# A change to a kernel

A Trainium2 kernel in Tile for eight cores. Each change is traced through the code before it is run; then its result is given, and at the end why.

## The inputs

From the reference program:

~~~python
kernel_name = 'mk_seq_preln_d2_jaxref_r8_9781be'
~~~

The reference program's inputs, by name, type and shape, before any split over the cores:

~~~text
L0_attn_x: bfloat16 [8, 256, 128]
L0_attn_Wqa: bfloat16 [128, 64]
L0_attn_Wqb: bfloat16 [64, 128]
L0_attn_Wkva: bfloat16 [128, 32]
L0_attn_Wkvb: bfloat16 [32, 64]
L0_attn_Wout: bfloat16 [128, 128]
L0_attn_bout: bfloat16 [128]
L0_ffn_W1: bfloat16 [8, 128, 512]
L0_ffn_b1: bfloat16 [8, 512]
L0_ffn_W2: bfloat16 [8, 512, 128]
L0_ffn_b2: bfloat16 [8, 128]
L0_ffn_gate_W: bfloat16 [128, 8]
L0_ffn_shared_W: bfloat16 [128, 128]
L0_ffn_shared_b: bfloat16 [128]
L0_ffn_gamma: bfloat16 [128]
L0_ffn_beta: bfloat16 [128]
L1_attn_norm_w: bfloat16 [128]
L1_attn_Wq: bfloat16 [128, 128]
L1_attn_Wk: bfloat16 [128, 128]
L1_attn_Wv: bfloat16 [128, 128]
L1_attn_Wo: bfloat16 [128, 128]
L1_attn_Wu: bfloat16 [128, 128]
L1_ffn_gate_w: bfloat16 [128, 8]
L1_ffn_gate_b: bfloat16 [8]
L1_ffn_w1: bfloat16 [8, 128, 512]
L1_ffn_b1: bfloat16 [8, 512]
L1_ffn_w2: bfloat16 [8, 512, 128]
L1_ffn_b2: bfloat16 [8, 128]
~~~

## The kernel

This version passes the check below. Parts that the changes do not touch are left out, as marked.

~~~python
import numpy as np
import ml_dtypes
from contextlib import ExitStack
import concourse.bass as bass
import concourse.tile as tile
from concourse import mybir
F32 = mybir.dt.float32
BF = mybir.dt.bfloat16
ALU = mybir.AluOpType
AF = mybir.ActivationFunctionType
AX = mybir.AxisListType
P = 128
def input_shard_spec():
    return {"L0_attn_x": (("core_a", "core_b", "hbm"), None, None)}
def _const_bf():
    i = np.arange(P)
    maskq = np.where(i[None, :] > i[:, None], -30000.0, 0.0)
    same = (i[:, None] // 32) == (i[None, :] // 32)
    cum = (same & (i[:, None] <= i[None, :])).astype(float)
    seg = ((i[:, None] // 32) == np.arange(4)[None, :]) / 32.0
    blk = ((i[:, None] // 8) == np.arange(16)[None, :]).astype(float)
    blk = np.repeat(blk[:, :, None], 9, axis=2).reshape(P, 144)
# ... lines 23 to 50 left out
def kernel(tc, ins, outs):
    nc = tc.nc
    V, S, G, T, SY = nc.vector, nc.scalar, nc.gpsimd, nc.tensor, nc.sync
    ET = mybir.EngineType
# ... lines 55 to 61 left out
    es = ExitStack()
    with tc.tile_pool(name="sb", bufs=1) as sb, tc.tile_pool(name="wk", bufs=2) as wk, es:
        made = {}
        def st(shape, dt, name):
            if name not in made:
                made[name] = sb.tile(shape, dt, name=name)
            return made[name]
# ... lines 69 to 73 left out
        def phase(**tags):
            close_phase()
            ph_["n"] += 1
            ph_["stack"] = ExitStack()
            ph_["ps"] = ph_["stack"].enter_context(
                tc.tile_pool(name=f"ps{ph_['n']}", bufs=1, space=bass.MemoryType.PSUM, reuse_waits="tile"))
            ph_["tags"] = tags
        def bank(name, tag="b", dt=F32):
            return ph_["ps"].tile([P, 512 if dt == F32 else 1024], dt, name=name, tag=tag, bufs=ph_["tags"][tag])
        es.enter_context(tc.manual_schedule(engines={ET.Activation, ET.PE, ET.DVE}))
        es.callback(close_phase)
        phase(b=8)
        x0 = st([P, 2, P], BF, "x0")
# ... lines 87 to 109 left out
        W1, W2, B2 = [], [], []
# ... lines 111 to 116 left out
        nw = st([P, 1], BF, "nw")
# ... lines 118 to 136 left out
        def c_(k):
            a, b = co[k]
            return cb[:, a:b]
# ... lines 140 to 143 left out
        G.affine_select(out=identt[:], in_=onesb[:], pattern=[[-1, P]], compare_op=ALU.is_equal, fill=0.0,
                        base=0, channel_multiplier=1)
        ident = identt[:]
        keep = st([P, P], BF, "keep")
        negj = st([P, P], BF, "negj")
        V.memset(negj[:], -1.0 / P)
        epst = st([P, 2], F32, "epst")
        V.memset(epst[:, 0:1], 1e-5)
        V.memset(epst[:, 1:2], 1e-11)
        eps5, eps11 = epst[:, 0:1], epst[:, 1:2]
        S.preload_act_table_set("natural_log_exp_and_others")
        def stats_a(x, i, name):
            mv = st([P, 2, 2], F32, name + "mv")
            b6 = wk.tile([P, 6], F32, name=f"{name}b6{i}", tag="b6", bufs=4)
            V.bn_stats(out=b6[:], in_=x[:, i, :])
            V.bn_aggr(out=mv[:, i, :], in_=b6[:])
            return mv
        def rsqrt(mv, i, name, scale=1.0, bias=None):
            rs = st([P, 2], F32, name + "rs")
            ln_ = wk.tile([P, 1], F32, name=f"{name}ln{i}", tag="ln_", bufs=4)
            S.activation(out=ln_[:], in_=mv[:, i, 1:2], func=AF.Ln, scale=scale, bias=eps5 if bias is None else bias)
            S.activation(out=rs[:, i:i + 1], in_=ln_[:], func=AF.Exp, scale=-0.5)
            return rs
        def warm(n, tag="b"):
            ph_["w"] = ph_.get("w", 0) + 1
            d = bank(f"warm{ph_['w']}", tag)
            for _ in range(n):
                T.matmul(d[:], lhsT=ident, rhs=W1[0][:, 0, :], start=True, stop=True, skip_group_check=True)
        def transposes(name, srcs, tag="b"):
            pt = bank(name, tag, BF)
            for k, s_ in enumerate(srcs):
                T.transpose(out=pt[:, k * P:(k + 1) * P], in_=s_, identity=ident)
            return pt
# ... lines 177 to 185 left out
        G.affine_select(out=keep[:], in_=onesb[:], pattern=[[1, P]], compare_op=ALU.is_ge, fill=0.0,
                        base=0, channel_multiplier=-1)
        keep64 = st([P, 64], BF, "keep64")
# ... lines 189 to 192 left out
        mv0 = [stats_a(x0, i, "a") for i in range(2)][0]
        S.copy(out=xT[:], in_=pxt[:, 0:256])
# ... lines 195 to 204 left out
        G.tensor_copy(out=qd, in_=q4)
        G.tensor_copy(out=wc[64:96, 128:160].rearrange("p (g d) -> p g d", g=4), in_=k4[:, :, :, 0])
        G.tensor_copy(out=wc[64:96, 320:352].rearrange("p (g d) -> p g d", g=4), in_=k4[:, :, :, 1])
        V.tensor_copy(out=wah[:], in_=pw[:, 0:96])
        V.tensor_copy(out=qsd[:, :, :, 0::2], in_=q4[:, :, :, 1::2])
        V.tensor_tensor(out=wal[:], in0=pw[:, 0:96], in1=wah[:], op=ALU.subtract)
        V.tensor_copy(out=qsd[:, :, :, 1::2], in_=q4[:, :, :, 0::2])
        V.tensor_copy(out=ksd[:, :, 0::2], in_=k4[:, :, 1::2, 0])
        V.tensor_copy(out=ksd[:, :, 1::2], in_=k4[:, :, 0::2, 0])
        pqa = bank("pqa")
        T.matmul(pqa[0:96, 0:256], lhsT=wah[:], rhs=xT[:], start=True, stop=False)
        T.matmul(pqa[0:96, 0:256], lhsT=wal[:], rhs=xT[:], start=False, stop=True)
        for i in range(2):
            rs0 = rsqrt(mv0, i, "a")
        qah = st([96, 256], BF, "qah")
        qal = st([96, 256], BF, "qal")
        V.tensor_copy(out=qah[:], in_=pqa[0:96, 0:256])
        V.tensor_tensor(out=qal[:], in0=pqa[0:96, 0:256], in1=qah[:], op=ALU.subtract)
        cst = st([P, 2, 16], F32, "cst")
        rot = st([P, 2, 2, 160], F32, "rot")
# ... lines 225 to 281 left out
        def attn0(check):
# ... lines 283 to 287 left out
            def scores(u):
                p, g = u
                s2 = bank(f"s{p}{g}", "s")
                r = slice(32 * g, 32 * g + 32)
                if p < 2:
                    T.matmul(s2[:], lhsT=kT[r, 0:P], rhs=qT[r, 2 * p:2 * p + 2, :].rearrange("p j t -> p (j t)"),
                             start=True, stop=True)
                else:
                    T.matmul(s2[:], lhsT=kT[r, P:256], rhs=qT[r, :, P:256], start=True, stop=True)
                pT = pTs[u] = wk.tile([P, 512], BF, name=f"pT{p}{g}", tag="pT", bufs=12)
                S.activation(out=pT[:], in_=s2[:], func=AF.Exp, scale=float(8 ** -0.5))
                if p < 2:
                    v_ = pT[:].rearrange("p (j i t) -> p j i t", j=2, i=2)[:, :, 0, :]
                else:
                    v_ = pT[:].rearrange("p (j t) -> p j t", j=4)
                masks[u] = (v_, 2 if p < 2 else 4)
            def mask(u):
                v_, n = masks[u]
                kp = keep[:].unsqueeze(1).to_broadcast([P, n, P])
                if check:
                    V.tensor_tensor(out=v_, in0=v_, in1=kp, op=ALU.mult)
                else:
                    V.scalar_tensor_tensor(out=v_, in0=v_, scalar=1e30, in1=kp, op0=ALU.min, op1=ALU.mult)
            def values(u):
                p, g = u
                pT = pTs[u]
                first = u == (0, 0)
                for jj in range(2 if p < 2 else 4):
                    h = 4 * g + jj + (2 * p if p < 2 else 0)
                    if p < 2:
                        b = 2 * jj * P
                        T.matmul(o_ps[0][:, h, :], lhsT=pT[:, b:b + P], rhs=vau[:, 0, g, :],
                                 start=first and jj == 0, stop=True, skip_group_check=True)
                        T.matmul(o_ps[1][:, h, :], lhsT=pT[:, b + P:b + 256], rhs=vau[:, 0, g, :],
                                 start=first and jj == 0, stop=False, skip_group_check=True)
                    else:
                        T.matmul(o_ps[1][:, h, :], lhsT=pT[:, jj * P:(jj + 1) * P], rhs=vau[:, 1, g, :],
                                 start=False, stop=True, skip_group_check=True)
# ... lines 326 to 328 left out
            px = [None, None]
            mv = [None]
            def finish(i):
                V.reciprocal(out=rsum[:, i, :], in_=o_ps[i][:, :, 8])
                V.tensor_tensor(out=ob[:, i, :].rearrange("p (h d) -> p h d", d=8), in0=o_ps[i][:, :, 0:8],
                                in1=rsum[:, i, :].unsqueeze(2).to_broadcast([P, 16, 8]), op=ALU.mult)
            def project(i):
                pt = transposes(f"pot{i}", [ob[:, i, :]], "s")
                (V.tensor_copy if i else S.copy)(out=oT[:, i, :], in_=pt[:, 0:P])
                px[i] = bank(f"px{i}", "s")
                T.matmul(px[i][:, 0:P], lhsT=oT[:, i, :], rhs=wout[:], start=True, stop=True)
            def residual(i):
                V.tensor_tensor(out=x1[:, i, :], in0=px[i][:, 0:P], in1=xp[:, i, :], op=ALU.add)
            U = units
            for k in range(6):
                scores(U[k])
            for k in range(0, 12, 2):
                mask(U[k])
                if k == 8:
                    finish(0)
                mask(U[k + 1])
                values(U[k])
                values(U[k + 1])
                if k + 6 < 12:
                    scores(U[k + 6])
                    scores(U[k + 7])
                if k == 8:
                    project(0)
            residual(0)
            mv = stats_a(x1, 0, "f0")
            finish(1)
            project(1)
            return mv, residual
        def sums_ok():
            rsum = made["rsum"]
            ok = st([P, 2, 32], F32, "ok")
            rs_ = rsum[:].rearrange("p i h -> p (i h)")
            V.tensor_scalar(out=ok[:, 0], in0=rs_, scalar1=1e-30, scalar2=None, op0=ALU.is_gt)
            V.scalar_tensor_tensor(out=ok[:, 1], in0=rs_, scalar=1e30, in1=ok[:, 0], op0=ALU.is_lt, op1=ALU.mult)
            okb = st([P, 1], BF, "okb")
            V.tensor_reduce(out=okb[:], in_=ok[:, 1], axis=AX.X, op=ALU.min)
            return okb
# ... lines 371 to 395 left out
        def ffn_front(l, x, gate_w, mv, residual, fill, after_gate):
# ... lines 397 to 401 left out
            rs = st([P, 2], F32, f"f{l}rs")
            def evict(dst, pt, i):
                if l == 0:
                    V.tensor_copy(out=dst[:, i * P:(i + 1) * P], in_=pt[:, 0:P])
                else:
                    V.tensor_copy(out=dst[:].rearrange("p (q m) -> p q m", q=2)[:, :, 64 * i:64 * i + 64],
                                  in_=pt[:, 0:P].rearrange("p (m q) -> p q m", q=2))
            def norm(i):
                m_, r_ = mv[:, i, 0:1], rs[:, i:i + 1]
                V.tensor_scalar(out=hh[:, i, :], in0=x[:, i, :], scalar1=m_, scalar2=r_, op0=ALU.subtract, op1=ALU.mult)
                G.tensor_scalar(out=hf[:, i, :], in0=x[:, i, :], scalar1=m_, scalar2=r_, op0=ALU.subtract, op1=ALU.mult)
                G.tensor_tensor(out=hl[:, i, :], in0=hf[:, i, :], in1=hh[:, i, :], op=ALU.subtract)
            rsqrt(mv, 0, f"f{l}")
            norm(0)
            residual(1)
            phase(y=2, h=5, m=1)
            stats_a(x, 1, f"f{l}")
            rsqrt(mv, 1, f"f{l}")
            if l == 0:
                S.preload_act_table_set("gelu_and_others")
            evict(hT, transposes(f"ph{l}0", [hh[:, 0, :]], "y"), 0)
            norm(1)
            fill()
            evict(hT, transposes(f"ph{l}1", [hh[:, 1, :]], "y"), 1)
            early = [ffn_w1(l, hT, 0)]
            for i in range(2):
                evict(hlT, transposes(f"pl{l}{i}", [hl[:, i, :]], "y"), i)
            top = st([P, 2, 8], F32, f"top{l}")
            lgs = st([P, 2, 8], F32, f"lgs{l}")
# ... lines 431 to 445 left out
        def ffn_w1(l, hT, e, mid=None):
            hs = [wk.tile([P, 2, 256], BF, name=f"hE{l}{e}{a}", tag="hE", bufs=8) for a in range(2)]
            pHs = [None, None]
            def mm(a):
                pHs[a] = bank(f"pH{l}{e}{a}", "h")
                for k in range(2):
                    c = 2 * a + k
                    T.matmul(pHs[a][:, k * 256:(k + 1) * 256], lhsT=W1[l][:, e, c * P:(c + 1) * P], rhs=hT[:], start=True, stop=True)
            def act(a):
                for k in range(2):
                    b = b1T[:, l, 4 * e + 2 * a + k:4 * e + 2 * a + k + 1]
                    o = pHs[a][:, k * 256:(k + 1) * 256]
                    if l == 0 or a == 0 or e < 3:
                        S.activation(out=hs[a][:, k, :], in_=o, func=AF.Gelu if l == 0 else AF.Relu, bias=b)
                    else:
                        V.tensor_scalar(out=hs[a][:, k, :], in0=o, scalar1=b, scalar2=0.0, op0=ALU.add, op1=ALU.max)
            mm(0)
            mm(1)
            act(0)
            if mid is not None:
                mid()
            act(1)
            return hs
        def ffn_w2(l, e, hs, comb, acc, dst):
            for i in range(2):
                py = bank(f"py{l}{e}{i}", "y")
                for c in range(4):
                    T.matmul(py[:, 0:P], lhsT=hs[c // 2][:, c % 2, i * P:(i + 1) * P], rhs=W2[l][:, e, c, :],
                             start=(c == 0), stop=(c == 3))
                V.scalar_tensor_tensor(out=dst[:, i, :], in0=py[:, 0:P], scalar=comb[:, i, e:e + 1],
                                       in1=acc[:, i, :], op0=ALU.mult, op1=ALU.add)
        def ffn_experts(l, hT, early, comb, first, acc, dst, hooks):
            hs = list(early)
            for e in range(8):
                ffn_w2(l, e, hs[e], comb, first if e == 0 else acc, dst if e == 7 else acc)
                if len(hs) < 8:
                    hs.append(ffn_w1(l, hT, len(hs)))
                for h in hooks.get(e, ()):
                    h()
        def b2_hooks(l, comb, acc):
            cbf = st([P, 2, 8], BF, f"cbf{l}")
            cT = st([8, 256], BF, f"cT{l}")
            t = {}
            def a():
                V.tensor_copy(out=cbf[:], in_=comb[:])
# ... lines 491 to 493 left out
                    T.transpose(out=t["p"][0:8, i * P:(i + 1) * P], in_=cbf[:, i, :], identity=ident)
            def c():
                V.tensor_copy(out=cT[:], in_=t["p"][0:8, 0:256])
                t["b"] = bank(f"pb{l}", "m")
                for i in range(2):
                    T.matmul(t["b"][:, i * P:(i + 1) * P], lhsT=cT[:, i * P:(i + 1) * P], rhs=B2[l][:], start=True, stop=True)
            def d():
                V.tensor_tensor(out=acc[:], in0=acc[:], in1=t["b"][:, 0:256].rearrange("p (i d) -> p i d", i=2), op=ALU.add)
            return {0: [a], 1: [b], 2: [c], 3: [d]}
        def ffn0(mv, residual, first):
            def fill():
                if first:
                    pb1 = bank("pb1", "h", BF)
                    for l in range(2):
                        T.transpose(out=pb1[:, l * 32:(l + 1) * 32], in_=b1s[:, l, :], identity=ident[0:32, 0:32])
                    S.copy(out=b1T[:].rearrange("p l c -> p (l c)"), in_=pb1[:, 0:64])
                warm(3, "h")
# ... lines 511 to 543 left out
            if first:
                t = {}
                def sums():
                    t["ok"] = sums_ok()
                def count():
                    t["pf"] = count_ok(t["ok"])
                def store():
                    V.tensor_copy(out=flag[:], in_=t["pf"][0:1, 0:1])
                def lw_t():
                    t["lw"] = transposes("plw", [lw[:, k, :] for k in range(5)], "m")
                def lw_out():
                    V.tensor_copy(out=lwT[:].rearrange("p k d -> p (k d)"), in_=t["lw"][:, 0:640])
                    V.tensor_copy(out=nwf[:], in_=nw[:])
                for k, f in [(0, sums), (3, count), (4, store), (4, lw_t), (5, lw_out)]:
                    hooks.setdefault(k, []).append(f)
            ffn_experts(0, hT, early, comb, shh, acc, acc, hooks)
            S.preload_act_table_set("natural_log_exp_and_others")
            x2 = st([P, 2, P], F32, "x2")
            mv = [stats_a(acc, i, "o") for i in range(2)][0]
            for i in range(2):
                rs = rsqrt(mv, i, "o")
            def scaled(i):
                V.scalar_tensor_tensor(out=x2[:, i], in0=acc[:, i], scalar=mv[:, i, 0:1], in1=gb[:, 0, :],
                                       op0=ALU.subtract, op1=ALU.mult)
            def added(i):
                V.scalar_tensor_tensor(out=x2[:, i], in0=x2[:, i], scalar=rs[:, i:i + 1], in1=x1b[:, i],
                                       op0=ALU.mult, op1=ALU.add)
            return x2, scaled, added
        lwT = st([P, 5, P], BF, "lwT")
        nwf = st([P, 1], F32, "nwf")
        def attn1(x2, scaled, added):
# ... lines 575 to 581 left out
            added(0)
            scaled(1)
            mv = stats_a(x2, 0, "c")
            added(1)
            stats_a(x2, 1, "c")
            for i in range(2):
                rx = rsqrt(mv, i, "cx", 1.0 + 1e-6, eps11)
            for i in range(2):
                rz = rsqrt(mv, i, "c")
            pts = []
            for i in range(2):
                V.tensor_scalar(out=xn[:, i], in0=x2[:, i], scalar1=mv[:, i, 0:1], scalar2=rx[:, i:i + 1],
                                op0=ALU.subtract, op1=ALU.mult)
                pts.append(transposes(f"pxn{i}", [xn[:, i]], "a"))
            for i in range(2):
                V.tensor_scalar(out=xnT[:, i], in0=pts[i][:, 0:P], scalar1=nwf[:, 0:1], scalar2=None, op0=ALU.mult)
            for i in range(2):
                V.tensor_scalar(out=zb[:, i], in0=x2[:, i], scalar1=mv[:, i, 0:1], scalar2=rz[:, i:i + 1],
                                op0=ALU.subtract, op1=ALU.mult)
                G.tensor_scalar(out=z[:, i], in0=x2[:, i], scalar1=mv[:, i, 0:1], scalar2=rz[:, i:i + 1],
                                op0=ALU.subtract, op1=ALU.mult)
            pqk = st([P, 2, 256], BF, "pqk")
            va2 = st([P, 2, 16, 9], BF, "va2")
            G.memset(va2[:], 1.0)
            pps, exs = [], []
            for i in range(2):
                pp = bank(f"pp{i}", "a")
                pps.append(pp)
                T.matmul(pp[:, 0:384], lhsT=xnT[:, i], rhs=lwT[:, 0:3].rearrange("p k d -> p (k d)"), start=True, stop=True)
                ex = wk.tile([P, 256], F32, name=f"ex{i}", tag="ex")
                exs.append(ex)
                S.activation(out=ex[:], in_=pp[:, 0:256], func=AF.Exp)
            for i in range(2):
                S.copy(out=va2[:, i, :, 0:8], in_=pps[i][:, 256:384].rearrange("p (h d) -> p h d", d=8))
            pzt = transposes("pzt", [zb[:, 0], zb[:, 1]], "b")
            pm = bank("pm", "l")
            for i in range(2):
                T.matmul(pm[:, 4 * i:4 * i + 4], lhsT=zb[:, i], rhs=c_("seg"), start=True, stop=True)
                T.matmul(pm[:, 128 + i * P:128 + (i + 1) * P], lhsT=c_("cum"), rhs=zb[:, i], start=True, stop=True)
            S.copy(out=zT[:].rearrange("p i t -> p (i t)"), in_=pzt[:, 0:256])
            mst = st([P, 8], BF, "mst")
            for i in range(2):
                V.tensor_scalar(out=exs[i][:], in0=exs[i][:], scalar1=1.0, scalar2=None, op0=ALU.min)
                V.scalar_tensor_tensor(out=pqk[:, i], in0=pps[i][:, 0:256], scalar=0.0, in1=exs[i][:], op0=ALU.max, op1=ALU.add)
                if i == 0:
                    V.tensor_copy(out=mst[:], in_=pm[:, 0:8])
            qTf = st([P, 2, P], BF, "qTf")
            kTf = st([P, 2, P], BF, "kTf")
            qm = st([P, 2, 4, P], BF, "qm")
            hmv = c_("hm").rearrange("p (j t) -> p j t", j=4)
            vflat = [va2[:, i].rearrange("p h d -> p (h d)") for i in range(2)]
            sbr = st([P, 7, 144], BF, "sbr")
            sbk = st([P, 7, 144], BF, "sbk")
            def qk_transposes(i):
                ptq = transposes(f"ptq{i}", [pqk[:, i, 0:P]], "b")
                ptk = transposes(f"ptk{i}", [pqk[:, i, P:256]], "b")
                V.tensor_tensor(out=qm[:, i], in0=ptq[:, 0:P].unsqueeze(1).to_broadcast([P, 4, P]), in1=hmv, op=ALU.mult)
                S.copy(out=kTf[:, i], in_=ptk[:, 0:P])
                S.copy(out=qTf[:, i], in_=ptq[:, 0:P])
            def states(q):
                pst = bank(f"pst{q}", "b")
                nn = 3 if q < 2 else 1
                for n in range(3 * q, 3 * q + nn):
                    o = pst[:, (n % 3) * 144:(n % 3) * 144 + 144]
                    if n < 4:
                        m = 32 * (n + 1)
                        T.matmul(o, lhsT=pqk[0:m, 0, 128:256], rhs=vflat[0][0:m], start=True, stop=True)
                    else:
                        m = 32 * (n - 3)
                        T.matmul(o, lhsT=pqk[:, 0, 128:256], rhs=vflat[0], start=True, stop=False)
                        T.matmul(o, lhsT=pqk[0:m, 1, 128:256], rhs=vflat[1][0:m], start=False, stop=True)
                S.copy(out=sbr[:, 3 * q:3 * q + nn, :].rearrange("p n c -> p (n c)"), in_=pst[:, 0:nn * 144])
            def states_out(q):
                nn = 3 if q < 2 else 1
                V.tensor_tensor(out=sbk[:, 3 * q:3 * q + nn, :], in0=sbr[:, 3 * q:3 * q + nn, :],
                                in1=c_("blk").unsqueeze(1).to_broadcast([P, nn, 144]), op=ALU.mult)
            aT = [wk.tile([P, 2, 4, 64], BF, name=f"aT{g}", tag="aT", bufs=4) for g in range(4)]
            pas = {}
            def lin_scores():
                for g in range(4):
                    pas[g] = bank(f"pa{g}", "a")
                for i in range(2):
                    for h in range(2):
                        t = slice(64 * h, 64 * h + 64)
                        for g in range(4):
                            r = slice(32 * g, 32 * g + 32)
                            T.matmul(pas[g][t, i * 256:i * 256 + 256].rearrange("p (j t) -> p j t", j=4),
                                     lhsT=kTf[r, i, t], rhs=qm[r, i, :, t], start=True, stop=True,
                                     skip_group_check=True)
            def lin_mask(g, direct):
                k64 = keep64[:].unsqueeze(1).to_broadcast([P, 8, 64])
                dst = aT[g][:].rearrange("p i j t -> p (i j) t")
                src = pas[g][:].rearrange("p (x t) -> p x t", t=64)
                if not direct:
                    S.copy(out=dst, in_=src)
                    src = dst
                V.tensor_tensor(out=dst, in0=src, in1=k64, op=ALU.mult)
            qk_transposes(0)
            states(0)
            qk_transposes(1)
            lin_scores()
            pu = bank("pu", "b")
            for i in range(2):
                T.matmul(pu[:, i * P:(i + 1) * P], lhsT=zT[:, i], rhs=lwT[:, 4], start=True, stop=True)
            T.matmul(pu[:, 256:264], lhsT=lw[:, 4, :], rhs=mst[:], start=True, stop=True)
            wst = st([P, 8], BF, "wst")
            ub = st([P, 2, P], F32, "ub")
            V.tensor_copy(out=wst[:], in_=pu[:, 256:264])
            S.copy(out=ub[:].rearrange("p i d -> p (i d)"), in_=pu[:, 0:256])
            states(1)
            lin_mask(0, True)
            L = st([P, 2, 9], F32, "L")
            scr = st([P, 2, P], F32, "scr")
            pl = bank("plg", "b")
# ... lines 696 to 700 left out
            V.scalar_tensor_tensor(out=L[:, :, 0:8], in0=pl[:, 0:16].rearrange("p (i n) -> p i n", i=2),
                                   scalar=float(128 ** -0.5), in1=cf[:, 32:50].rearrange("p (i n) -> p i n", i=2)[:, :, 0:8],
                                   op0=ALU.mult, op1=ALU.add)
            lm = st([P, 2], F32, "lm")
            V.tensor_reduce(out=lm[:], in_=L[:], axis=AX.X, op=ALU.max)
            V.tensor_tensor(out=L[:], in0=L[:], in1=lm[:].unsqueeze(2).to_broadcast([P, 2, 9]), op=ALU.subtract)
            S.activation(out=L[:], in_=L[:], func=AF.Exp)
            lin_mask(1, False)
            states(2)
            states_out(0)
            V.tensor_reduce(out=lm[:], in_=L[:], axis=AX.X, op=ALU.add)
            rec = st([P, 2], F32, "rec")
            V.reciprocal(out=rec[:], in_=lm[:])
            gbf = st([P, 2, 8], BF, "gbf")
            V.tensor_tensor(out=gbf[:], in0=L[:, :, 0:8], in1=rec[:].unsqueeze(2).to_broadcast([P, 2, 8]), op=ALU.mult)
            gcur = st([P, 2], F32, "gcur")
            V.tensor_tensor(out=gcur[:], in0=L[:, :, 8], in1=rec[:], op=ALU.mult)
            xg = st([P, 2, P], F32, "xg")
            for i in range(2):
                G.tensor_scalar(out=z[:, i], in0=z[:, i], scalar1=gcur[:, i:i + 1], scalar2=None, op0=ALU.mult)
                G.tensor_tensor(out=xg[:, i], in0=z[:, i], in1=x2[:, i], op=ALU.add)
            gT = st([8, 256], BF, "gT")
            ao = st([P, 2, P], BF, "ao")
# ... lines 724 to 726 left out
            def lin_values(i):
                pn[i] = bank(f"pn{i}", "b")
                num = pn[i][:, 0:144]
                for h in range(2):
                    t = slice(64 * h, 64 * h + 64)
                    inter = 2 * (2 * i + h) - 1
                    if inter > 0:
                        T.matmul(num[t, :], lhsT=qTf[:, i, t], rhs=sbk[:, inter, :], start=True, stop=False,
                                 skip_group_check=True)
                    for g in range(4):
                        for j in range(4):
                            c = 4 * g + j
                            T.matmul(num[t, 9 * c:9 * c + 9], lhsT=aT[g][t, i, j, :], rhs=va2[t, i, c, :],
                                     start=(inter < 0), stop=True, skip_group_check=True)
            def lin_out(i):
                nv = pn[i][:, 0:144].rearrange("p (h d) -> p h d", d=9)
                V.tensor_scalar(out=den[:, i], in0=nv[:, :, 8], scalar1=1e-6, scalar2=None, op0=ALU.add)
                V.reciprocal(out=den[:, i], in_=den[:, i])
                V.tensor_tensor(out=ao[:, i].rearrange("p (h d) -> p h d", d=8), in0=nv[:, :, 0:8],
                                in1=den[:, i].unsqueeze(2).to_broadcast([P, 16, 8]), op=ALU.mult)
            def ao_out(i):
                pt = transposes(f"pat{i}", [ao[:, i]], "b")
                S.copy(out=aoT[:, i], in_=pt[:, 0:P])
            pgt = bank("pgt", "b", BF)
            for i in range(2):
                T.transpose(out=pgt[0:8, i * P:(i + 1) * P], in_=gbf[:, i, :], identity=ident)
            lin_mask(2, True)
            V.tensor_copy(out=gT[:], in_=pgt[0:8, 0:256])
            lin_mask(3, False)
            lin_values(0)
            pgs = st([P, 10, P], BF, "pgs")
            pg_sb = st([P, 10, P], BF, "pg_sb")
            order = [(0, n) for n in range(3)] + [(1, n) for n in range(7)]
            def gate_rows(i, a, b):
                pG = bank(f"pG{a}", "a")
                for k in range(a, b):
                    n = order[k][1]
                    T.matmul(pG[:, (k - a) * P:(k - a + 1) * P], lhsT=sel[:, n * P:(n + 1) * P],
                             rhs=gT[:, i * P:(i + 1) * P], start=True, stop=True)
                S.copy(out=pgs[:, a:b, :].rearrange("p n t -> p (n t)"), in_=pG[:, 0:(b - a) * P])
                return i, a, b
            def gated(i, a, b):
                V.tensor_tensor(out=pg_sb[:, a:b, :], in0=pgs[:, a:b, :],
                                in1=qTf[:, i].unsqueeze(1).to_broadcast([P, b - a, P]), op=ALU.mult)
            states_out(1)
            r0_ = gate_rows(0, 0, 3)
            r1_ = gate_rows(1, 3, 7)
            r2_ = gate_rows(1, 7, 10)
            lin_values(1)
            states_out(2)
            lin_out(0)
            gated(*r0_)
            gated(*r1_)
            lin_out(1)
            gated(*r2_)
            ao_out(0)
            x3 = st([P, 2, P], F32, "x3")
            t3 = st([P, 2, P], F32, "t3")
            pxo = [bank(f"pxo{i}", "a") for i in range(2)]
            def project(i, a, b):
                o = pxo[i][:, 0:P]
                for k in range(a, b):
                    n = order[k][1]
                    T.matmul(o, lhsT=pg_sb[:, k, :],
                             rhs=sbk[:, n, :].rearrange("p (h d) -> p h d", d=9)[:, :, 0:8], start=(k == a), stop=(k == b - 1))
            def attend(i):
                T.matmul(pxo[i][:, P:256], lhsT=aoT[:, i], rhs=lwT[:, 3], start=True, stop=True)
            def residual(i):
                V.tensor_tensor(out=t3[:, i], in0=pxo[i][:, 0:P], in1=xg[:, i], op=ALU.add)
                V.scalar_tensor_tensor(out=x3[:, i], in0=pxo[i][:, P:256], scalar=gcur[:, i:i + 1], in1=t3[:, i],
                                       op0=ALU.mult, op1=ALU.add)
            project(0, 0, 3)
            attend(0)
            ao_out(1)
            residual(0)
            mv3 = stats_a(x3, 0, "f1")
            project(1, 3, 10)
            attend(1)
            return x3, mv3, residual
        mine = st([P, 2, P], BF, "mine")
        def ffn1(x3, mv, residual):
            x3b = st([P, 2, P], BF, "x3b")
            acc = st([P, 2, P], F32, "acc1")
# ... lines 810 to 814 left out
            def fill():
                G.tensor_copy(out=x3b[:], in_=x3[:])
                warm(3, "h")
# ... lines 818 to 842 left out
~~~

## The check

Each version is built for the chip and then run in the instruction-level simulator with its race detector on. The run must end, and the outputs must be finite and agree with the reference within bounds. A version can fail by a data race, a semaphore race, a deadlock, NaN or inf, wrong values, a read of memory that it has not written, or a refusal by the build. The simulator fills memory that was never written with NaN and refuses most reads of bytes that still belong to an earlier tile. Tile gives a tile its slot at its first write; tiles of one tag take their slots in the order in which the code first writes them, while other ready work may be reordered; a deadlock over slots is found when the kernel is built. The race detector takes semaphore waits and drains, with what follows from them, as order. Queue order serves between TensorE's matmuls and transposes, except in the row-tile case below; on another engine it does not order a compute instruction's write after an earlier compute instruction's read, whatever the distance. It also counts as data races, when nothing orders them, two engines on one PSUM bank and 32-partition quadrant, reads included; two matmuls from different row tiles of one tiling mode into one bank and quadrant; and two Pool instructions in which different Q7 cores both read or both write the same 16 partitions, the cores being counted from each operand's start partition. A wait on an engine's compute instruction covers its earlier compute instructions. Most reads of SBUF or PSUM bytes last written under another tensor's name are refused, padding included.

## Change 1, to the kernel above

~~~diff
--- before.py
+++ after.py
@@ -80,7 +80,7 @@
             ph_["tags"] = tags
         def bank(name, tag="b", dt=F32):
             return ph_["ps"].tile([P, 512 if dt == F32 else 1024], dt, name=name, tag=tag, bufs=ph_["tags"][tag])
-        es.enter_context(tc.manual_schedule(engines={ET.Activation, ET.PE, ET.DVE}))
+        es.enter_context(tc.manual_schedule(engines={ET.Activation, ET.PE, ET.DVE, ET.Pool}))
         es.callback(close_phase)
         phase(b=8)
         x0 = st([P, 2, P], BF, "x0")
@@ -147,10 +147,8 @@
         keep = st([P, P], BF, "keep")
         negj = st([P, P], BF, "negj")
         V.memset(negj[:], -1.0 / P)
-        epst = st([P, 2], F32, "epst")
-        V.memset(epst[:, 0:1], 1e-5)
-        V.memset(epst[:, 1:2], 1e-11)
-        eps5, eps11 = epst[:, 0:1], epst[:, 1:2]
+        nhalf = st([P, 2], F32, "nhalf")
+        V.memset(nhalf[:], -0.5)
         S.preload_act_table_set("natural_log_exp_and_others")
         def stats_a(x, i, name):
             mv = st([P, 2, 2], F32, name + "mv")
@@ -158,12 +156,13 @@
             V.bn_stats(out=b6[:], in_=x[:, i, :])
             V.bn_aggr(out=mv[:, i, :], in_=b6[:])
             return mv
-        def rsqrt(mv, i, name, scale=1.0, bias=None):
+        def rsqrt(mv, i, name, eps=1e-5):
             rs = st([P, 2], F32, name + "rs")
-            ln_ = wk.tile([P, 1], F32, name=f"{name}ln{i}", tag="ln_", bufs=4)
-            S.activation(out=ln_[:], in_=mv[:, i, 1:2], func=AF.Ln, scale=scale, bias=eps5 if bias is None else bias)
-            S.activation(out=rs[:, i:i + 1], in_=ln_[:], func=AF.Exp, scale=-0.5)
+            ve = st([P, 2], F32, name + "ve")
+            G.tensor_scalar(out=ve[:, i], in0=mv[:, i, 1], scalar1=eps, scalar2=None, op0=ALU.add)
+            G.tensor_tensor(out=rs[:, i], in0=ve[:, i], in1=nhalf[:, i], op=ALU.pow)
             return rs
+        ONE = [slice(0, 1), slice(1, 2)]
         def warm(n, tag="b"):
             ph_["w"] = ph_.get("w", 0) + 1
             d = bank(f"warm{ph_['w']}", tag)
@@ -214,8 +213,7 @@
         pqa = bank("pqa")
         T.matmul(pqa[0:96, 0:256], lhsT=wah[:], rhs=xT[:], start=True, stop=False)
         T.matmul(pqa[0:96, 0:256], lhsT=wal[:], rhs=xT[:], start=False, stop=True)
-        for i in range(2):
-            rs0 = rsqrt(mv0, i, "a")
+        rs0 = rsqrt(mv0, slice(0, 2), "a")
         qah = st([96, 256], BF, "qah")
         qal = st([96, 256], BF, "qal")
         V.tensor_copy(out=qah[:], in_=pqa[0:96, 0:256])
@@ -329,12 +327,12 @@
             px = [None, None]
             mv = [None]
             def finish(i):
-                V.reciprocal(out=rsum[:, i, :], in_=o_ps[i][:, :, 8])
                 V.tensor_tensor(out=ob[:, i, :].rearrange("p (h d) -> p h d", d=8), in0=o_ps[i][:, :, 0:8],
                                 in1=rsum[:, i, :].unsqueeze(2).to_broadcast([P, 16, 8]), op=ALU.mult)
-            def project(i):
+            def turn(i):
                 pt = transposes(f"pot{i}", [ob[:, i, :]], "s")
                 (V.tensor_copy if i else S.copy)(out=oT[:, i, :], in_=pt[:, 0:P])
+            def project(i):
                 px[i] = bank(f"px{i}", "s")
                 T.matmul(px[i][:, 0:P], lhsT=oT[:, i, :], rhs=wout[:], start=True, stop=True)
             def residual(i):
@@ -345,6 +343,7 @@
             for k in range(0, 12, 2):
                 mask(U[k])
                 if k == 8:
+                    V.reciprocal(out=rsum[:, 0, :], in_=o_ps[0][:, :, 8])
                     finish(0)
                 mask(U[k + 1])
                 values(U[k])
@@ -353,10 +352,14 @@
                     scores(U[k + 6])
                     scores(U[k + 7])
                 if k == 8:
-                    project(0)
+                    turn(0)
+            S.preload_act_table_set("gelu_and_others")
+            project(0)
+            V.reciprocal(out=rsum[:, 1, :], in_=o_ps[1][:, :, 8])
             residual(0)
+            finish(1)
             mv = stats_a(x1, 0, "f0")
-            finish(1)
+            turn(1)
             project(1)
             return mv, residual
         def sums_ok():
@@ -407,22 +410,29 @@
                     V.tensor_copy(out=dst[:].rearrange("p (q m) -> p q m", q=2)[:, :, 64 * i:64 * i + 64],
                                   in_=pt[:, 0:P].rearrange("p (m q) -> p q m", q=2))
             def norm(i):
-                m_, r_ = mv[:, i, 0:1], rs[:, i:i + 1]
-                V.tensor_scalar(out=hh[:, i, :], in0=x[:, i, :], scalar1=m_, scalar2=r_, op0=ALU.subtract, op1=ALU.mult)
-                G.tensor_scalar(out=hf[:, i, :], in0=x[:, i, :], scalar1=m_, scalar2=r_, op0=ALU.subtract, op1=ALU.mult)
+                V.tensor_scalar(out=hh[:, i, :], in0=x[:, i, :], scalar1=mv[:, i, 0:1], scalar2=rs[:, i:i + 1],
+                                op0=ALU.subtract, op1=ALU.mult)
+            def norm_low(i):
+                G.tensor_scalar(out=hf[:, i, :], in0=x[:, i, :], scalar1=mv[:, i, 0:1], scalar2=rs[:, i:i + 1],
+                                op0=ALU.subtract, op1=ALU.mult)
                 G.tensor_tensor(out=hl[:, i, :], in0=hf[:, i, :], in1=hh[:, i, :], op=ALU.subtract)
-            rsqrt(mv, 0, f"f{l}")
-            norm(0)
-            residual(1)
+            rsqrt(mv, ONE[0], f"f{l}")
+            if l == 0:
+                norm(0)
+                residual(1)
             phase(y=2, h=5, m=1)
+            pt = transposes(f"ph{l}0", [hh[:, 0, :]], "y") if l == 0 else None
             stats_a(x, 1, f"f{l}")
-            rsqrt(mv, 1, f"f{l}")
-            if l == 0:
-                S.preload_act_table_set("gelu_and_others")
-            evict(hT, transposes(f"ph{l}0", [hh[:, 0, :]], "y"), 0)
+            rsqrt(mv, ONE[1], f"f{l}")
+            if l == 1:
+                norm(0)
+                pt = transposes(f"ph{l}0", [hh[:, 0, :]], "y")
             norm(1)
+            evict(hT, pt, 0)
             fill()
             evict(hT, transposes(f"ph{l}1", [hh[:, 1, :]], "y"), 1)
+            for i in range(2):
+                norm_low(i)
             early = [ffn_w1(l, hT, 0)]
             for i in range(2):
                 evict(hlT, transposes(f"pl{l}{i}", [hl[:, i, :]], "y"), i)
@@ -467,21 +477,27 @@
             act(1)
             return hs
         def ffn_w2(l, e, hs, comb, acc, dst):
-            for i in range(2):
-                py = bank(f"py{l}{e}{i}", "y")
-                for c in range(4):
-                    T.matmul(py[:, 0:P], lhsT=hs[c // 2][:, c % 2, i * P:(i + 1) * P], rhs=W2[l][:, e, c, :],
+            py = [bank(f"py{l}{e}{i}", "y") for i in range(2)]
+            runs = [(0, 3), (1, 3), (0, 4), (1, 4)] if e == 7 else [(0, 4), (1, 4)]
+            done = [0, 0]
+            for i, n in runs:
+                for c in range(done[i], n):
+                    T.matmul(py[i][:, 0:P], lhsT=hs[c // 2][:, c % 2, i * P:(i + 1) * P], rhs=W2[l][:, e, c, :],
                              start=(c == 0), stop=(c == 3))
-                V.scalar_tensor_tensor(out=dst[:, i, :], in0=py[:, 0:P], scalar=comb[:, i, e:e + 1],
+                done[i] = n
+            for i in range(2):
+                V.scalar_tensor_tensor(out=dst[:, i, :], in0=py[i][:, 0:P], scalar=comb[:, i, e:e + 1],
                                        in1=acc[:, i, :], op0=ALU.mult, op1=ALU.add)
         def ffn_experts(l, hT, early, comb, first, acc, dst, hooks):
             hs = list(early)
             for e in range(8):
+                for h in hooks.get(("v", e), ()):
+                    h()
                 ffn_w2(l, e, hs[e], comb, first if e == 0 else acc, dst if e == 7 else acc)
+                for h in hooks.get(("p", e), ()):
+                    h()
                 if len(hs) < 8:
                     hs.append(ffn_w1(l, hT, len(hs)))
-                for h in hooks.get(e, ()):
-                    h()
         def b2_hooks(l, comb, acc):
             cbf = st([P, 2, 8], BF, f"cbf{l}")
             cT = st([8, 256], BF, f"cT{l}")
@@ -494,12 +510,13 @@
                     T.transpose(out=t["p"][0:8, i * P:(i + 1) * P], in_=cbf[:, i, :], identity=ident)
             def c():
                 V.tensor_copy(out=cT[:], in_=t["p"][0:8, 0:256])
+            def d():
                 t["b"] = bank(f"pb{l}", "m")
                 for i in range(2):
                     T.matmul(t["b"][:, i * P:(i + 1) * P], lhsT=cT[:, i * P:(i + 1) * P], rhs=B2[l][:], start=True, stop=True)
-            def d():
+            def f():
                 V.tensor_tensor(out=acc[:], in0=acc[:], in1=t["b"][:, 0:256].rearrange("p (i d) -> p i d", i=2), op=ALU.add)
-            return {0: [a], 1: [b], 2: [c], 3: [d]}
+            return {("v", 0): [a], ("p", 0): [b], ("v", 1): [c], ("p", 1): [d], ("v", 2): [f]}
         def ffn0(mv, residual, first):
             def fill():
                 if first:
@@ -553,15 +570,15 @@
                     t["lw"] = transposes("plw", [lw[:, k, :] for k in range(5)], "m")
                 def lw_out():
                     V.tensor_copy(out=lwT[:].rearrange("p k d -> p (k d)"), in_=t["lw"][:, 0:640])
-                    V.tensor_copy(out=nwf[:], in_=nw[:])
-                for k, f in [(0, sums), (3, count), (4, store), (4, lw_t), (5, lw_out)]:
+                    V.tensor_scalar(out=nwf[:], in0=nw[:], scalar1=(1.0 + 1e-6) ** -0.5, scalar2=None, op0=ALU.mult)
+                for k, f in [(("v", 2), sums), (("p", 2), count), (("v", 3), store), (("p", 3), lw_t), (("v", 4), lw_out)]:
                     hooks.setdefault(k, []).append(f)
             ffn_experts(0, hT, early, comb, shh, acc, acc, hooks)
             S.preload_act_table_set("natural_log_exp_and_others")
             x2 = st([P, 2, P], F32, "x2")
-            mv = [stats_a(acc, i, "o") for i in range(2)][0]
-            for i in range(2):
-                rs = rsqrt(mv, i, "o")
+            for i in range(2):
+                mv = stats_a(acc, i, "o")
+                rs = rsqrt(mv, ONE[i], "o")
             def scaled(i):
                 V.scalar_tensor_tensor(out=x2[:, i], in0=acc[:, i], scalar=mv[:, i, 0:1], in1=gb[:, 0, :],
                                        op0=ALU.subtract, op1=ALU.mult)
@@ -582,12 +599,11 @@
             added(0)
             scaled(1)
             mv = stats_a(x2, 0, "c")
+            rx = rsqrt(mv, ONE[0], "cx", 1e-11 / (1.0 + 1e-6))
             added(1)
             stats_a(x2, 1, "c")
-            for i in range(2):
-                rx = rsqrt(mv, i, "cx", 1.0 + 1e-6, eps11)
-            for i in range(2):
-                rz = rsqrt(mv, i, "c")
+            rsqrt(mv, ONE[1], "cx", 1e-11 / (1.0 + 1e-6))
+            rz = rsqrt(mv, slice(0, 2), "c")
             pts = []
             for i in range(2):
                 V.tensor_scalar(out=xn[:, i], in0=x2[:, i], scalar1=mv[:, i, 0:1], scalar2=rx[:, i:i + 1],
@@ -603,16 +619,15 @@
             pqk = st([P, 2, 256], BF, "pqk")
             va2 = st([P, 2, 16, 9], BF, "va2")
             G.memset(va2[:], 1.0)
-            pps, exs = [], []
+            pps, exs, rls = [], [], []
             for i in range(2):
                 pp = bank(f"pp{i}", "a")
                 pps.append(pp)
                 T.matmul(pp[:, 0:384], lhsT=xnT[:, i], rhs=lwT[:, 0:3].rearrange("p k d -> p (k d)"), start=True, stop=True)
-                ex = wk.tile([P, 256], F32, name=f"ex{i}", tag="ex")
-                exs.append(ex)
-                S.activation(out=ex[:], in_=pp[:, 0:256], func=AF.Exp)
-            for i in range(2):
-                S.copy(out=va2[:, i, :, 0:8], in_=pps[i][:, 256:384].rearrange("p (h d) -> p h d", d=8))
+                exs.append(wk.tile([P, 256], F32, name=f"ex{i}", tag="ex"))
+                rls.append(wk.tile([P, 256], F32, name=f"rl{i}", tag="rl"))
+                S.activation(out=exs[i][:], in_=pp[:, 0:256], func=AF.Exp)
+                S.activation(out=rls[i][:], in_=pp[:, 0:256], func=AF.Relu)
             pzt = transposes("pzt", [zb[:, 0], zb[:, 1]], "b")
             pm = bank("pm", "l")
             for i in range(2):
@@ -620,11 +635,8 @@
                 T.matmul(pm[:, 128 + i * P:128 + (i + 1) * P], lhsT=c_("cum"), rhs=zb[:, i], start=True, stop=True)
             S.copy(out=zT[:].rearrange("p i t -> p (i t)"), in_=pzt[:, 0:256])
             mst = st([P, 8], BF, "mst")
-            for i in range(2):
-                V.tensor_scalar(out=exs[i][:], in0=exs[i][:], scalar1=1.0, scalar2=None, op0=ALU.min)
-                V.scalar_tensor_tensor(out=pqk[:, i], in0=pps[i][:, 0:256], scalar=0.0, in1=exs[i][:], op0=ALU.max, op1=ALU.add)
-                if i == 0:
-                    V.tensor_copy(out=mst[:], in_=pm[:, 0:8])
+            def feature(i):
+                V.scalar_tensor_tensor(out=pqk[:, i], in0=exs[i][:], scalar=1.0, in1=rls[i][:], op0=ALU.min, op1=ALU.add)
             qTf = st([P, 2, P], BF, "qTf")
             kTf = st([P, 2, P], BF, "kTf")
             qm = st([P, 2, 4, P], BF, "qm")
@@ -632,12 +644,6 @@
             vflat = [va2[:, i].rearrange("p h d -> p (h d)") for i in range(2)]
             sbr = st([P, 7, 144], BF, "sbr")
             sbk = st([P, 7, 144], BF, "sbk")
-            def qk_transposes(i):
-                ptq = transposes(f"ptq{i}", [pqk[:, i, 0:P]], "b")
-                ptk = transposes(f"ptk{i}", [pqk[:, i, P:256]], "b")
-                V.tensor_tensor(out=qm[:, i], in0=ptq[:, 0:P].unsqueeze(1).to_broadcast([P, 4, P]), in1=hmv, op=ALU.mult)
-                S.copy(out=kTf[:, i], in_=ptk[:, 0:P])
-                S.copy(out=qTf[:, i], in_=ptq[:, 0:P])
             def states(q):
                 pst = bank(f"pst{q}", "b")
                 nn = 3 if q < 2 else 1
@@ -668,28 +674,43 @@
                             T.matmul(pas[g][t, i * 256:i * 256 + 256].rearrange("p (j t) -> p j t", j=4),
                                      lhsT=kTf[r, i, t], rhs=qm[r, i, :, t], start=True, stop=True,
                                      skip_group_check=True)
-            def lin_mask(g, direct):
-                k64 = keep64[:].unsqueeze(1).to_broadcast([P, 8, 64])
+            k64 = keep64[:].unsqueeze(1).to_broadcast([P, 8, 64])
+            def lin_evict(g):
+                S.copy(out=aT[g][:].rearrange("p i j t -> p (i j) t"), in_=pas[g][:].rearrange("p (x t) -> p x t", t=64))
+            def lin_mask(E, g, direct):
                 dst = aT[g][:].rearrange("p i j t -> p (i j) t")
-                src = pas[g][:].rearrange("p (x t) -> p x t", t=64)
-                if not direct:
-                    S.copy(out=dst, in_=src)
-                    src = dst
-                V.tensor_tensor(out=dst, in0=src, in1=k64, op=ALU.mult)
+                src = pas[g][:].rearrange("p (x t) -> p x t", t=64) if direct else dst
+                E.tensor_tensor(out=dst, in0=src, in1=k64, op=ALU.mult)
+            feature(0)
+            ptq, ptk = [None, None], [None, None]
+            def qk_transposes(i):
+                ptq[i] = transposes(f"ptq{i}", [pqk[:, i, 0:P]], "b")
+                ptk[i] = transposes(f"ptk{i}", [pqk[:, i, P:256]], "b")
+            def q_mask(i):
+                V.tensor_tensor(out=qm[:, i], in0=ptq[i][:, 0:P].unsqueeze(1).to_broadcast([P, 4, P]), in1=hmv, op=ALU.mult)
+            def k_out(i):
+                S.copy(out=kTf[:, i], in_=ptk[i][:, 0:P])
             qk_transposes(0)
-            states(0)
-            qk_transposes(1)
-            lin_scores()
+            V.tensor_copy(out=mst[:], in_=pm[:, 0:8])
+            feature(1)
+            k_out(0)
             pu = bank("pu", "b")
             for i in range(2):
                 T.matmul(pu[:, i * P:(i + 1) * P], lhsT=zT[:, i], rhs=lwT[:, 4], start=True, stop=True)
             T.matmul(pu[:, 256:264], lhsT=lw[:, 4, :], rhs=mst[:], start=True, stop=True)
+            q_mask(0)
+            qk_transposes(1)
+            k_out(1)
             wst = st([P, 8], BF, "wst")
             ub = st([P, 2, P], F32, "ub")
             V.tensor_copy(out=wst[:], in_=pu[:, 256:264])
+            q_mask(1)
+            lin_scores()
             S.copy(out=ub[:].rearrange("p i d -> p (i d)"), in_=pu[:, 0:256])
-            states(1)
-            lin_mask(0, True)
+            for i in range(2):
+                S.copy(out=va2[:, i, :, 0:8], in_=pps[i][:, 256:384].rearrange("p (h d) -> p h d", d=8))
+            for i in range(2):
+                S.copy(out=qTf[:, i], in_=ptq[i][:, 0:P])
             L = st([P, 2, 9], F32, "L")
             scr = st([P, 2, P], F32, "scr")
             pl = bank("plg", "b")
@@ -704,10 +725,14 @@
             lm = st([P, 2], F32, "lm")
             V.tensor_reduce(out=lm[:], in_=L[:], axis=AX.X, op=ALU.max)
             V.tensor_tensor(out=L[:], in0=L[:], in1=lm[:].unsqueeze(2).to_broadcast([P, 2, 9]), op=ALU.subtract)
+            lin_evict(3)
             S.activation(out=L[:], in_=L[:], func=AF.Exp)
-            lin_mask(1, False)
-            states(2)
-            states_out(0)
+            lin_mask(G, 3, False)
+            lin_mask(V, 0, True)
+            lin_evict(1)
+            states(0)
+            states(1)
+            lin_evict(2)
             V.tensor_reduce(out=lm[:], in_=L[:], axis=AX.X, op=ALU.add)
             rec = st([P, 2], F32, "rec")
             V.reciprocal(out=rec[:], in_=lm[:])
@@ -715,6 +740,8 @@
             V.tensor_tensor(out=gbf[:], in0=L[:, :, 0:8], in1=rec[:].unsqueeze(2).to_broadcast([P, 2, 8]), op=ALU.mult)
             gcur = st([P, 2], F32, "gcur")
             V.tensor_tensor(out=gcur[:], in0=L[:, :, 8], in1=rec[:], op=ALU.mult)
+            lin_mask(V, 1, False)
+            lin_mask(V, 2, False)
             xg = st([P, 2, P], F32, "xg")
             for i in range(2):
                 G.tensor_scalar(out=z[:, i], in0=z[:, i], scalar1=gcur[:, i:i + 1], scalar2=None, op0=ALU.mult)
@@ -727,21 +754,23 @@
             def lin_values(i):
                 pn[i] = bank(f"pn{i}", "b")
                 num = pn[i][:, 0:144]
+                for c in range(16):
+                    for h in range(2):
+                        t = slice(64 * h, 64 * h + 64)
+                        T.matmul(num[t, 9 * c:9 * c + 9], lhsT=aT[c // 4][t, i, c % 4, :], rhs=va2[t, i, c, :],
+                                 start=(c == 0), stop=False, skip_group_check=True)
                 for h in range(2):
                     t = slice(64 * h, 64 * h + 64)
                     inter = 2 * (2 * i + h) - 1
                     if inter > 0:
-                        T.matmul(num[t, :], lhsT=qTf[:, i, t], rhs=sbk[:, inter, :], start=True, stop=False,
+                        T.matmul(num[t, :], lhsT=qTf[:, i, t], rhs=sbk[:, inter, :], start=False, stop=True,
                                  skip_group_check=True)
-                    for g in range(4):
-                        for j in range(4):
-                            c = 4 * g + j
-                            T.matmul(num[t, 9 * c:9 * c + 9], lhsT=aT[g][t, i, j, :], rhs=va2[t, i, c, :],
-                                     start=(inter < 0), stop=True, skip_group_check=True)
-            def lin_out(i):
+            def lin_den(i):
                 nv = pn[i][:, 0:144].rearrange("p (h d) -> p h d", d=9)
                 V.tensor_scalar(out=den[:, i], in0=nv[:, :, 8], scalar1=1e-6, scalar2=None, op0=ALU.add)
                 V.reciprocal(out=den[:, i], in_=den[:, i])
+            def lin_out(i):
+                nv = pn[i][:, 0:144].rearrange("p (h d) -> p h d", d=9)
                 V.tensor_tensor(out=ao[:, i].rearrange("p (h d) -> p h d", d=8), in0=nv[:, :, 0:8],
                                 in1=den[:, i].unsqueeze(2).to_broadcast([P, 16, 8]), op=ALU.mult)
             def ao_out(i):
@@ -750,9 +779,9 @@
             pgt = bank("pgt", "b", BF)
             for i in range(2):
                 T.transpose(out=pgt[0:8, i * P:(i + 1) * P], in_=gbf[:, i, :], identity=ident)
-            lin_mask(2, True)
+            states_out(0)
             V.tensor_copy(out=gT[:], in_=pgt[0:8, 0:256])
-            lin_mask(3, False)
+            states_out(1)
             lin_values(0)
             pgs = st([P, 10, P], BF, "pgs")
             pg_sb = st([P, 10, P], BF, "pg_sb")
@@ -768,40 +797,46 @@
             def gated(i, a, b):
                 V.tensor_tensor(out=pg_sb[:, a:b, :], in0=pgs[:, a:b, :],
                                 in1=qTf[:, i].unsqueeze(1).to_broadcast([P, b - a, P]), op=ALU.mult)
-            states_out(1)
             r0_ = gate_rows(0, 0, 3)
+            states(2)
+            lin_values(1)
             r1_ = gate_rows(1, 3, 7)
             r2_ = gate_rows(1, 7, 10)
-            lin_values(1)
+            gated(*r0_)
+            lin_den(0)
             states_out(2)
             lin_out(0)
-            gated(*r0_)
             gated(*r1_)
+            lin_den(1)
+            gated(*r2_)
             lin_out(1)
-            gated(*r2_)
-            ao_out(0)
             x3 = st([P, 2, P], F32, "x3")
             t3 = st([P, 2, P], F32, "t3")
-            pxo = [bank(f"pxo{i}", "a") for i in range(2)]
+            pxr = [None, None]
+            pxa = [None, None]
             def project(i, a, b):
-                o = pxo[i][:, 0:P]
+                pxr[i] = bank(f"pxr{i}", "a")
                 for k in range(a, b):
                     n = order[k][1]
-                    T.matmul(o, lhsT=pg_sb[:, k, :],
+                    T.matmul(pxr[i][:, 0:P], lhsT=pg_sb[:, k, :],
                              rhs=sbk[:, n, :].rearrange("p (h d) -> p h d", d=9)[:, :, 0:8], start=(k == a), stop=(k == b - 1))
             def attend(i):
-                T.matmul(pxo[i][:, P:256], lhsT=aoT[:, i], rhs=lwT[:, 3], start=True, stop=True)
+                pxa[i] = bank(f"pxa{i}", "a")
+                T.matmul(pxa[i][:, 0:P], lhsT=aoT[:, i], rhs=lwT[:, 3], start=True, stop=True)
             def residual(i):
-                V.tensor_tensor(out=t3[:, i], in0=pxo[i][:, 0:P], in1=xg[:, i], op=ALU.add)
-                V.scalar_tensor_tensor(out=x3[:, i], in0=pxo[i][:, P:256], scalar=gcur[:, i:i + 1], in1=t3[:, i],
+                V.scalar_tensor_tensor(out=x3[:, i], in0=pxa[i][:, 0:P], scalar=gcur[:, i:i + 1], in1=t3[:, i],
                                        op0=ALU.mult, op1=ALU.add)
             project(0, 0, 3)
+            ao_out(0)
+            project(1, 3, 10)
+            ao_out(1)
             attend(0)
-            ao_out(1)
+            attend(1)
+            for i in range(2):
+                V.tensor_tensor(out=t3[:, i], in0=pxr[i][:, 0:P], in1=xg[:, i], op=ALU.add)
             residual(0)
+            residual(1)
             mv3 = stats_a(x3, 0, "f1")
-            project(1, 3, 10)
-            attend(1)
             return x3, mv3, residual
         mine = st([P, 2, P], BF, "mine")
         def ffn1(x3, mv, residual):
~~~

### Trace

1. Hunks in order.
- `manual_schedule` gains `ET.Pool`.
- `epst` goes; `nhalf` [P,2] F32 arrives, written by `V.memset`.
- `rsqrt` moves from ACT (Ln, Exp) to Pool (add, `pow`) through a new tile `ve`, with `i` now a slice.
- `rs0` becomes one call on `slice(0, 2)`.
- attn0: the reciprocal leaves `finish`; `turn` splits from `project` (tag "s"); a gelu table preload moves here.
- ffn_front: `norm_low` is split off, and `residual(1)` is only for `l == 0`.
- `ffn_w2` opens both `py` banks (tag "y") together; for e = 7 the accumulation is interleaved.
- Hooks get keys ("v", e) and ("p", e); `b2_hooks` is re-split (tag "m").
- `nwf` takes the factor (1+1e-6)^-0.5.
- attn1: `rls` is new, `feature` replaces the min/max pair; the `ptq`/`ptk`/`pu` order (tag "b"), the `qTf` and `va2` copies and `states` all move.
- `lin_mask` takes an engine; `lin_evict` is new.
- `lin_values` puts the intra-chunk products first, and `pxo` becomes `pxr` and `pxa` (tag "a").

2. `rsqrt` on Pool. `mv[:, i, 1]` with `slice(0, 2)` is [P,2]; with `ONE[0]` it is [P,1]. `ve[:, i]`, `rs[:, i]` and `nhalf[:, i]` match. All are in SBUF, which Pool can reach. `ve` is written by the add before `pow` reads it, on the same partitions, so each Q7 core reads its own 16. `nhalf` is written whole by the memset. For "cx" the algebra holds: ((1+1e-6)v + 1e-11)^-0.5 equals (v + 1e-11/(1+1e-6))^-0.5 times (1+1e-6)^-0.5, and the second factor now sits in `nwf`. The Trainium skill does not say whether Pool takes `pow`; this stays a small doubt.

3. attn0. Does `finish(1)` still get its `rsum`? `V.reciprocal(out=rsum[:, 1, :], ...)` precedes it after the last `values`. `rsum[:, 0, :]` is written at k = 8 before `finish(0)`; the last p < 2 pair in `units` is in left-out lines, and the placement relative to `finish(0)` is the old one. `project(0)` reads `oT` from `turn(0)`. Closed.

4. ffn_front. For l = 0, `pt` is opened after `phase(y=2, h=5, m=1)`, so it belongs to the live pool; y holds ph0, then ph1, two slots. For l = 1, `residual(1)` already ran in attn1, so `x[:, 1]` is written before `stats_a(x, 1, ...)`. `norm_low` reads `hh`, written by `norm`. Closed.

5. `ffn_w2` at e = 7: runs (0,3), (1,3), (0,4), (1,4). Bank py0 gets c = 0,1,2, then c = 3; py1 is a different bank, so neither `start` clears the other's bits. Two y slots suffice. The single m slot: the b transpose is read by c at ("v",1), `pb` opens at ("p",1) and is read by f at ("v",2); count's bank opens at ("p",2) and is read at ("v",3); `plw` opens at ("p",3) and is read at ("v",4). Each reader precedes the next opener. Closed.

6. attn1, how many banks has tag "b"? The `phase` call is in lines 575 to 581, left out, but the printed code bounds it. `lin_scores` opens `pa0` to `pa3` in "a", and its first i, h pass writes all four before any reader: `pas[g]` is read only by `lin_evict`/`lin_mask` afterwards. So a is at least 4. `pm = bank("pm", "l")` makes l at least 1. Each bank tile is 512 x 4 = 2048 bytes, one whole bank, and PSUM has 8 banks per partition. No `phase(` stands between `pzt` and `lin_scores`, so one pool serves them all. Hence b is at most 8 - 4 - 1 = 3.

7. Is a late `va2` copy a hazard for "a"? `pa2`, `pa3` take over from `pp0`, `pp1`, whose last reader is `S.copy(out=va2[:, i, :, 0:8], ...)`. On ACT that copy follows `k_out(1)` and the `ub` copy, neither of which reads `pas`. PE would merely wait. Closed by itself, as far as ACT gets there.

8. Tag "b" by hand with three slots A, B, C, first writes in code order.
- `pzt`: A, released by `S.copy(out=zT...)`.
- `ptq0`: B. Readers: `q_mask(0)` on DVE and `S.copy(out=qTf[:, 0], in_=ptq[0][:, 0:P])`.
- `ptk0`: C, released by `k_out(0)`.
- `pu`: A after the zT copy. Readers: the `wst` copy on DVE and `S.copy(out=ub..., in_=pu[:, 0:256])`.
- `ptq1`: C after `k_out(0)`. Readers: `q_mask(1)` and the `qTf` copy for i = 1.
- `ptk1`: a fourth tile while `ptq0`, `pu` and `ptq1` are all held.

9. Which ACT instruction frees a slot for `ptk1`? ACT order as written: zT copy, `k_out(0)`, `k_out(1)`, `ub` copy, two `va2` copies, two `qTf` copies. ACT is in `manual_schedule`, so it keeps this order. `k_out(1)` is `S.copy(out=kTf[:, 1], in_=ptk[1][:, 0:P])`, which needs the `ptk1` transpose. That transpose needs `pu` released (the `ub` copy) or `ptq0` or `ptq1` released (the `qTf` copies), all of which stand behind `k_out(1)` on ACT. The cycle closes: `ptk1` transpose, then slot release by ACT, then `k_out(1)`, then `ptk1` transpose. Fewer slots than three only make it worse.

10. Did the old order have it? There `qk_transposes(0)` carried its own `kTf` and `qTf` copies directly, and `pu` was opened after both pairs. At `ptk1` the earlier tiles' readers were all ahead on ACT. The change that hoists `pu` between the pairs and delays the `qTf` copies creates the cycle.

11. Remaining places. `lin_values`: c = 0 with `start` clears the bits of its own 64-partition half only; c = 1 to 15 then overwrite on clear bits, and the `inter` product adds on set bits, so values hold. `feature` computes min(exp,1)+relu, as before. `lin_mask(G, 3, False)` reads `aT[3]` in SBUF, not PSUM, so it is legal for Pool. `pxr`, `pxa` hold four "a" banks after the pG banks are evicted. None of these fails earlier.

12. Weighing: the slot cycle at `ptk1` rests on printed lines plus the 8-bank limit and holds on every schedule that keeps ACT's order. The Pool `pow` doubt is smaller. The forecast is a deadlock over "b" slots, found when the kernel is built.

Verdict before the run: it deadlocks (chance of passing: 5 in 100).

### Result

The version deadlocked.

~~~text
concourse.bass_interp.DeadlockException: Deadlock detected!
Tile ptk1_819 (needed by I-820, InstMatmult from kernel.py::174) is waiting for a slot of tag 'b' of pool 'ps4' (bufs=3); all of that tag's slots are held by ptq0_805, ptq1_817, pu_812.
If the tiles on a line above must be live at the same time, raise bufs= for their tag or give some of them another tag.
Core 0, ins I-821, InstTensorCopy from kernel.py::692 deadlocked waiting for instruction I-820, InstMatmult from kernel.py::174 to complete in instruction I-821
Core 0, ins I-830, InstMatmult from kernel.py::674 deadlocked waiting for instruction I-820, InstMatmult from kernel.py::174 to start in instruction I-830
Core 0, ins I-831, InstMatmult from kernel.py::674 deadlocked waiting for instruction I-830, InstMatmult from kernel.py::674 to start in instruction I-831
Core 0, ins I-832, InstMatmult from kernel.py::674 deadlocked waiting for instruction I-831, InstMatmult from kernel.py::674 to start in instruction I-832
Core 0, ins I-835, InstMatmult from kernel.py::674 deadlocked waiting for instruction I-834, InstMatmult from kernels/tile
~~~

## Trying a fix

Steps 8 and 9 found it: `ptk1_819`, needed by I-820, lacks a "b" slot because `ptq0_805`, `ptq1_817` and `pu_812` hold all three, and I-821 is `k_out(1)`. One reader of a held tile must precede `k_out(1)` on ACT; the `ub` copy needs nothing later.

~~~diff
--- before.py
+++ after.py
@@ -700,12 +700,12 @@
             T.matmul(pu[:, 256:264], lhsT=lw[:, 4, :], rhs=mst[:], start=True, stop=True)
             q_mask(0)
-            qk_transposes(1)
-            k_out(1)
             wst = st([P, 8], BF, "wst")
             ub = st([P, 2, P], F32, "ub")
             V.tensor_copy(out=wst[:], in_=pu[:, 256:264])
+            S.copy(out=ub[:].rearrange("p i d -> p (i d)"), in_=pu[:, 0:256])
+            qk_transposes(1)
+            k_out(1)
             q_mask(1)
             lin_scores()
-            S.copy(out=ub[:].rearrange("p i d -> p (i d)"), in_=pu[:, 0:256])
             for i in range(2):
                 S.copy(out=va2[:, i, :, 0:8], in_=pps[i][:, 256:384].rearrange("p (h d) -> p h d", d=8))
~~~

Both readers of `pu` now depend only on earlier work, so `ptk1` takes the slot of `pu`; PE and DVE keep their order. `plg` then takes the slot that `k_out(1)` frees, and the later "b" tiles count out at three. `pa2` and `pa3` wait for the `va2` copies, which need no score. The main risk is a fault that the deadlock hid, such as a Pool race in the new fixed order or one in left-out lines. Chance of passing: 72 in 100.

The patched version passed the check.

The run confirms that `ptk1` gets a slot, and no hidden fault showed; the patched version was not run on a chip. The try counted the later "b" tiles without the left-out lines around `plg`; for those lines only the passing run speaks. The patch cures the fault. It gives up a little of the change: `k_out(1)`, and with it `lin_scores`, now stands behind the `ub` copy on ACT. "must precede `k_out(1)`" is too strong: opening `pu` after both pairs would leave the slots of `pzt` and `ptk0` to `ptq1` and `ptk1`, and the ACT copies that free these two stand ahead of `k_out(1)`.

## Why change 1 failed

The rule comes from the check's slot text: a tile gets its slot at its first write and waits while other tiles hold every slot of its tag. `manual_schedule` keeps ACT in written order, so a copy cannot move ahead to free one. Before the change, the ACT copies that read the first pair and `pst0` stood ahead of the copies of the second pair, and `pu` came after both pairs.

On a chip. The build stops while the instructions are being ordered, so no program exists and nothing reaches a chip.

The trace in hindsight. Steps 8 and 9 decided it. Step 6 drew its bound of at most three from printed lines and the 8-bank limit, without the left-out `phase` call; the message confirms 3. The doubt of step 2 over `pow` on Pool is settled for this check by the patched version, which keeps that line; no chip run shows it. The attn0 order in step 3 and the bank reuse in step 11 also stand in the patched version. One sentence of step 10 says too much: in the old order the `qTf` copy that reads `ptq1` stood behind the `kTf` copy that reads `ptk1`, so not all earlier readers were ahead on ACT. Those of the first pair and of `pst0` were, which was enough for the step's conclusion.

To carry over. When copies out of PSUM are postponed or a new tile is opened between pairs of one tag, list that tag's tiles in first-write order and check that the reader which frees each needed slot does not stand, on an engine kept in written order, behind an instruction that needs the waiting tile.
